# A change to a kernel

A Trainium2 kernel in raw Bass. Each change is traced through the code before it is run; then its result is given, and at the end why.

## The inputs

The reference program's inputs, by name, type and shape:

~~~text
x: float32 [64, 64, 128]
ctx_1024: float32 [64, 64, 128]
mask_BxS2_fk1: float32 [64, 64]
mask_BxS2_ik0: int32 [64, 64]
L0_xattn_Wq: float32 [128, 1024]
L0_xattn_Wk: float32 [128, 1024]
L0_xattn_Wv: float32 [128, 1024]
L0_xattn_Wo: float32 [1024, 128]
L0_ffn_rW1: float32 [128, 512]
L0_ffn_rb1: float32 [512]
L0_ffn_rW2: float32 [512, 512]
L0_ffn_rb2: float32 [512]
L0_ffn_rW3: float32 [512, 8]
L0_ffn_rb3: float32 [8]
L0_ffn_eW1: float32 [8, 128, 512]
L0_ffn_eb1: float32 [8, 512]
L0_ffn_eW2: float32 [8, 512, 128]
L0_ffn_eb2: float32 [8, 128]
L1_xattn_q_w: float32 [128, 128]
L1_xattn_q_b: float32 [128]
L1_xattn_k_w: float32 [128, 128]
L1_xattn_k_b: float32 [128]
L1_xattn_v_w: float32 [128, 128]
L1_xattn_v_b: float32 [128]
L1_ffn_kernel: bfloat16 [128, 128]
L1_ffn_input_scale: float32 [1]
L1_ffn_kernel_scale: float32 [1]
L1_ffn_bias: bfloat16 [128]
L2_xattn_Wq: float32 [128, 128]
L2_xattn_bq: float32 [128]
L2_xattn_Wk: float32 [128, 128]
L2_xattn_bk: float32 [128]
L2_xattn_Wv: float32 [128, 128]
L2_xattn_bv: float32 [128]
L2_xattn_Wo: float32 [128, 128]
L2_xattn_bo: float32 [128]
L2_ffn_router_w: float32 [8, 128]
L2_ffn_w1: float32 [8, 512, 128]
L2_ffn_b1: float32 [8, 512]
L2_ffn_w2: float32 [8, 128, 512]
L2_ffn_b2: float32 [8, 128]
L3_xattn_q_w: float32 [128, 128]
L3_xattn_q_b: float32 [128]
L3_xattn_k_w: float32 [128, 128]
L3_xattn_k_b: float32 [128]
L3_xattn_v_w: float32 [128, 128]
L3_xattn_v_b: float32 [128]
L3_xattn_o_w: float32 [128, 128]
L3_xattn_o_b: float32 [128]
L3_ffn_router_w: float32 [8, 128]
L3_ffn_experts_bias: float32 [8]
L3_ffn_w1: float32 [8, 128, 256]
L3_ffn_w3: float32 [8, 128, 256]
L3_ffn_w2: float32 [8, 256, 128]
L3_ffn_sw1: float32 [1, 128, 256]
L3_ffn_sw3: float32 [1, 128, 256]
L3_ffn_sw2: float32 [1, 256, 128]
~~~

## The kernel

This version passes the check below. Parts that the changes do not touch are left out, as marked.

~~~python
import itertools
from contextlib import ExitStack
import numpy as np
import concourse.bass as bass
from concourse import mybir
F32 = mybir.dt.float32
F32R = mybir.dt.float32r
BF16 = mybir.dt.bfloat16
U32 = mybir.dt.uint32
I32 = mybir.dt.int32
ALU = mybir.AluOpType
ACT = mybir.ActivationFunctionType
AX = mybir.AxisListType.X
P = 128
# ... lines 15 to 23 left out
UTOK = UNIT * P
EXPERTS = 8
# ... lines 26 to 73 left out
    def inside(self, n):
        return self.i is not None or 0 <= self.off < n
# ... lines 76 to 86 left out
    at = u.at(k, c)
# ... lines 88 to 94 left out
        self.bank = [self.banks[:, 512 * n:512 * n + 512] for n in range(8)]
# ... lines 96 to 128 left out
NEWTON_STEPS = 3
# ... lines 130 to 157 left out
    for _ in range(NEWTON_STEPS):
# ... lines 159 to 170 left out
def some_links(links, count):
    for _ in itertools.islice(links, count):
        pass
def norm_scale(core, dve, tiles):
    some_links(norm_links(core, dve, tiles), NORM_LINKS)
def normalize(core, u, out, rstd, sem, k=1, c=0):
    at = u.at(k, c)
    one = slice(at, at + 1) if isinstance(at, int) else bass.ds(at, 1)
    ins = core.nc.vector.tensor_scalar(out, tile_of(core.x, u, k, c), core.mean[:, one], rstd[:, one],
                                       ALU.subtract, ALU.mult)
    if sem is not None:
        ins.then_inc(sem, 1)
def allocate(core, names, stack=None):
    for group in names:
        core.groups[group] = GROUPS[group]
        core.loaded[group] = core.sem("loaded_" + group)
        core.loads[group] = DMA_INC * len(GROUPS[group])
# ... lines 188 to 191 left out
        for name, _, _ in GROUPS[group]:
# ... lines 193 to 195 left out
        for name, shape, _ in GROUPS[group]:
# ... lines 197 to 208 left out
    part = X_PIECES[n]
# ... lines 210 to 216 left out
        ins = core.nc.vector.bn_stats(core.stats[:, t], core.x[:, t])
# ... lines 218 to 220 left out
def wide_attention(core, later):
# ... lines 222 to 224 left out
    GROUP, SLOTS, MASKS, KEPT, LAG = 4, 2, 3, 3, 6
    TOK = GROUP * P
    N_GROUPS = TILES // GROUP
    with ExitStack() as stack:
# ... lines 229 to 257 left out
        normed, pt_made, pt_taken, headed = sem("normed"), sem("pt_made"), sem("pt_taken"), sem("headed")
        ht_taken, made_y, added = sem("ht_taken"), sem("made_y"), sem("added")
# ... lines 260 to 270 left out
        inside = lambda j: 0 <= j < TILES
# ... lines 272 to 274 left out
        with nc.Block() as block:
            @block.sync
            def _(sp):
# ... lines 278 to 289 left out
                for s in range(TILES + LAG):
                    if starts_group(s):
                        g = s // GROUP
                        slot, tiles = g % SLOTS, slice(s, s + GROUP)
# ... lines 294 to 654 left out
    for _ in range(n):
        core.nc.tensor.matmul(bank[:], core.w["route_lower"][:], moving, start=True, stop=True)
DUOS = TILES // 2
def duo_of(buffer, u):
    at = u.at(2, 0)
    span = slice(at, at + 2) if isinstance(at, int) else bass.ds(at, 2)
    return buffer[:, span, :]
def narrow_attention(core, name, over_keys, masked_keys, later=(), early=True):
# ... lines 663 to 670 left out
    with ExitStack() as stack:
# ... lines 672 to 676 left out
        x_t = sb("x_t", [P, 2 * P])
# ... lines 678 to 713 left out
        pt_made, pt_taken, headed = sem("pt_made"), sem("pt_taken"), sem("headed")
        halved, summed, inverted, scaled, normed = sem("halved"), sem("summed"), sem("inverted"), sem("scaled"), sem("normed")
        ht_made, ht_taken, made_y = sem("ht_made"), sem("ht_taken"), sem("made_y")
        based_ready, added, duo_stats_made = sem("based_ready"), sem("added"), sem("duo_stats_made")
        s_bank = core.bank[0:4]
        pt_bank = core.bank[4:6]
        p_bank = core.bank[6]
        h_bank = core.bank[7] if over_keys else core.bank[4]
# ... lines 722 to 726 left out
        with nc.Block() as block:
# ... lines 728 to 818 left out
            def _(dve):
# ... lines 820 to 865 left out
                def take_outputs(f):
                    dve.wait_ge(made_y, f.at(1, 1))
                    dve.wait_ge(based_ready, f.at(1, 1))
                    nc.vector.tensor_tensor(duo_of(core.x, f).rearrange(flat), y_bank[:, 256:512],
                                            based[f.parity][:].rearrange(flat), ALU.add).then_inc(added, 1)
# ... lines 871 to 897 left out
                def body(s):
# ... lines 899 to 911 left out
                    if f.inside(DUOS):
                        pv = h_bank[:, 0:2 * HEADS * (hd + 1)].rearrange("p (n d) -> p n d", d=hd + 1)
                        dve.wait_ge(headed, f.at(2, 2))
# ... lines 915 to 919 left out
                        if not projects:
                            dve.wait_ge(normed, f.at(1, 1))
                            dve.wait_ge(based_ready, f.at(1, 1))
                            nc.vector.tensor_tensor(duo_of(core.x, f), heads[:], based[f.parity][:], ALU.add).then_inc(added, 1)
# ... lines 924 to 931 left out
                def duo_stats(f):
                    dve.wait_ge(added, f.at(1, 1))
# ... lines 934 to 941 left out
            def _(act):
# ... lines 943 to 953 left out
                def take_top(b, n):
                    rows = slice(64 * n, 64 * n + 64)
                    act.wait_ge(top_turned, b.at(2, 1 + n))
                    nc.scalar.copy(top_t[rows], top_bank[n][rows, 0:P]).then_inc(top_taken, 1)
                def body(s):
# ... lines 959 to 961 left out
                    if f.inside(DUOS) and projects and over_keys:
                        act.wait_ge(ht_made, f.at(1, 1))
                        nc.scalar.copy(heads_t[:].rearrange(flat), h_bank[:, 0:256]).then_inc(ht_taken, 1)
                    if p.inside(DUOS):
                        act.wait_ge(xt_made, p.at(1, 1))
                        nc.scalar.copy(x_t[:], p_bank[:, 0:256]).then_inc(xt_taken, 1)
                    if s.inside(DUOS) and not over_keys:
                        normalise(s)
                    def take_probs(t):
                        for n in range(2):
                            act.wait_ge(pt_made, c.at(4, 2 * t + n + 1))
                            if n == 0 and c.past(1):
                                act.wait_ge(headed, c.at(2, -1 + t))
# ... lines 975 to 989 left out
                    if a.inside(DUOS) and not over_keys:
                        act.wait_ge(headed, a.at(1, 1))
                        if a.past(1):
                            act.wait_ge(made_y, a.at(1, 0))
                        nc.scalar.copy(heads_t[:].rearrange("p t g q -> p (t g q)"), h_bank[:, 0:4 * SEQ]).then_inc(ht_taken, 1)
                    if b.inside(DUOS) and not over_keys:
                        take_top(b, 1)
                        if b.past(2):
                            act.wait_ge(headed, b.at(1, -1))
# ... lines 999 to 1008 left out
                    if b.inside(DUOS):
                        if over_keys:
                            act.wait_ge(v_made, b.at(1, 1))
                            if b.past(2):
                                act.wait_ge(headed, b.at(2, -2))
# ... lines 1014 to 1027 left out
            def _(pe):
# ... lines 1029 to 1099 left out
                def outputs(u):
# ... lines 1101 to 1104 left out
                    else:
                        if u.past(1):
                            pe.wait_ge(added, u.at(1, 0))
# ... lines 1108 to 1138 left out
                def attend(u, t):
                    if t == 0:
                        pe.wait_ge(v_taken, u.at(1, 1))
                        if u.past(1):
                            if projects:
                                pe.wait_ge(added, u.at(1, 0))
# ... lines 1145 to 1155 left out
                    ins.then_inc(headed, 1)
                def attend_over_queries(u):
# ... lines 1158 to 1169 left out
                    ins.then_inc(headed, 1)
# ... lines 1171 to 1210 left out
    at = u.at(UNIT, 0)
# ... lines 1212 to 1257 left out
def fp8_product(core):
    nc, w = core.nc, core.w
    with ExitStack() as stack:
# ... lines 1261 to 1273 left out
        y_summed, added, stats_made = sem("y_summed"), sem("added"), sem("stats_made")
# ... lines 1275 to 1278 left out
        with nc.Block() as block:
            @block.vector
            def _(dve):
# ... lines 1282 to 1315 left out
                def stats(u):
                    dve.wait_ge(added, u + 1)
# ... lines 1318 to 1337 left out
            def _(pool):
                arrived(core, pool, "fp8")
                for u in range(UNITS):
                    pool.wait_ge(y_cast, u + 1)
                    if u >= 2:
                        pool.wait_ge(added, u - 1)
# ... lines 1344 to 1347 left out
                    nc.gpsimd.tensor_tensor(x_of(u), x_of(u), y_biased[u % 2][:], ALU.add).then_inc(added, 1)
            @block.scalar
            def _(act):
# ... lines 1351 to 1372 left out
                def take_turned(u):
# ... lines 1374 to 1376 left out
                    nc.scalar.copy(x_qt[u % 2][:], t_bf[u % 2]).then_inc(xt_taken, 1)
# ... lines 1378 to 1411 left out
def unit_stats(core, dve, added, u):
    dve.wait_ge(added, u.at(1, 1))
    dve.wait_ge(added, 1)
# ... lines 1415 to 1426 left out
def sparse_experts(core, name, out=None):
# ... lines 1428 to 1438 left out
    with ExitStack() as stack:
# ... lines 1440 to 1444 left out
        x_t = sb("x_t", [P, UNITS if gated else 2, UTOK])
        logits = sb("logits", [P, TILES, EXPERTS])
        match = sb("match", [P, TILES, EXPERTS])
        best = sb("best", [P, 2, TILES])
        first = sb("first", [P, TILES])
# ... lines 1450 to 1452 left out
        before = sb("before", [P, 2, (TILES + 1) * EXPERTS], BF16)
# ... lines 1454 to 1487 left out
        lt_made, lt_taken, logits_made = sem("lt_made"), sem("lt_taken"), sem("logits_made")
        route, counted, ranked = sem("route"), sem("counted"), sem("ranked")
# ... lines 1490 to 1506 left out
        place = {b: n for n, (routed, b) in enumerate(order) if routed}
        items = lambda n: order[n] if 0 <= n < len(order) else None
        with nc.Block() as block:
            @block.sync
            def _(sp):
# ... lines 1512 to 1514 left out
                for b in range(FILLED):
                    sp.wait_ge(y_taken, place[b] + 1)
# ... lines 1517 to 1532 left out
            def _(dve):
# ... lines 1534 to 1556 left out
                for n2 in range(2):
                    dve.wait_ge(logits_made, UNITS // 2 * (n2 + 1))
# ... lines 1559 to 1581 left out
                dve.wait_ge(ranked, 1)
# ... lines 1583 to 1626 left out
                def stage(b):
                    e = dve.value_load(expert_of[0:1, b:b + 1], min_val=first_e, max_val=first_e + EXPERTS - 1)
                    if b >= STAGED:
                        dve.wait_ge(y_taken, place[b - STAGED] + 1)
# ... lines 1631 to 1654 left out
            def _(act):
                arrived(core, act, name, "route")
                def take_logits(u):
                    act.wait_ge(lt_made, u + 1)
                    if u >= 2:
                        act.wait_ge(logits_made, u - 1)
                    nc.scalar.copy(logits_t[u % 2][:], lt_bank[u % 2][:, 0:P]).then_inc(lt_taken, 1)
                for u in range(UNITS):
# ... lines 1663 to 1665 left out
                    nc.scalar.copy(x_t[:, u if gated else u % 2], core.bank[u % 2][:]).then_inc(xt_taken, 1)
# ... lines 1667 to 1678 left out
                def stage(b):
                    e = act.value_load(expert_of[0:1, b:b + 1], min_val=first_e, max_val=first_e + EXPERTS - 1)
                    if b >= STAGED:
                        act.wait_ge(y_taken, place[b - STAGED] + 1)
# ... lines 1683 to 1688 left out
                for n in range(len(order) + TO_HIDDEN):
                    if items(n):
# ... lines 1691 to 1694 left out
                        nc.scalar.copy(xb_t[b % DEEP][:], turn_bank[b % 2][:, 0:P]).then_inc(turn_taken, 1)
# ... lines 1696 to 1705 left out
            def _(pe):
                arrived(core, pe, "ident", name, "route")
                def make_logits(u):
                    pe.wait_ge(xt_taken, u + 1)
                    if u >= 2:
                        pe.wait_ge(lt_taken, u - 1)
                    for t in range(UNIT):
                        ins = nc.tensor.matmul(lt_bank[u % 2][32 * t:32 * t + 32, 0:P], w[name + "_rw"][:],
                                               x_t[:, u if gated else u % 2, t * P:(t + 1) * P], start=True, stop=True)
                    ins.then_inc(lt_made, 1)
                def turn_logits(u):
                    pe.wait_ge(lt_taken, u + 1)
                    at = u % (UNITS // 2) * P
                    nc.tensor.transpose(logits_bank[2 * u // UNITS][:, at:at + P], logits_t[u % 2][:], w["ident"][:]).then_inc(logits_made, 1)
# ... lines 1720 to 1745 left out
                ins.then_inc(ranked, 1)
# ... lines 1747 to 1785 left out
QUAD = 4
# ... lines 1787 to 1789 left out
class Dispatch:
    def __init__(self, core, stack):
        sb = lambda n, shape, dt=F32: core.sb("moe3_" + n, shape, dt, stack)
        self.xhat = sb("xhat", [P, TILES, ROW])
        self.x_t = sb("x_t", [P, UNITS, UTOK])
        self.logits = [sb(f"logits{n}", [P, QUAD, EXPERTS]) for n in range(2)]
        self.match = sb("match", [P, QUAD, EXPERTS])
        self.best = sb("best", [P, 2, QUAD])
        self.first = sb("first", [P, QUAD])
        self.one_hot = [sb(f"one_hot{n}", [P, 2, QUAD, EXPERTS]) for n in range(2)]
        self.chosen = [sb(f"chosen{n}", [P, QUAD, EXPERTS], BF16) for n in range(2)]
        self.tally = sb("tally", [P, EXPERTS])
        self.seen = [sb(f"seen{n}", [P, EXPERTS], BF16) for n in range(2)]
        self.ranks = sb("ranks", [P, QUAD, EXPERTS])
        self.placed = sb("placed", [P, 2, QUAD, EXPERTS])
        self.pos = sb("pos", [P, 2, QUAD])
# ... lines 1806 to 1809 left out
        self.sent = [core.sem(f"moe3_sent{n}") for n in range(QUAD)]
        self.bumped = core.sem("moe3_bumped")
    def send(self, core, pool, g, k, after):
        nc = core.nc
        tiles = slice(QUAD * g, QUAD * g + QUAD)
        pool.wait_ge(self.slotted, g + 1)
        if k == 1:
            for t in range(QUAD):
                pool.wait_ge(self.sent[t], after * DMA_INC)
            nc.gpsimd.tensor_copy(self.xhat[:, tiles, P].bitcast(U32), core.w["route_dest"][:, 1, tiles]).then_inc(self.bumped, 1)
            pool.wait_ge(self.bumped, g + 2)
        for t in range(QUAD):
            at = QUAD * g + t
            nc.gpsimd.indirect_dma_start(
                core.rows, bass.IndirectOffsetOnAxis(ap=self.slot[:, k, at:at + 1], axis=0), self.xhat[:, at], None
            ).then_inc(self.sent[t], DMA_INC)
# ... lines 1826 to 1831 stand in the diff
BACK_AT = {2: [3, 4], 3: [5], 4: [6, 7], 5: [8], 6: [9, 10], 7: [11], 8: [12], 9: [13], 10: [14], 11: [15]}
BACK_LINKS = {3: 2, 4: 3, 7: 4, 11: 5}
def attention_into_experts(core, d, out):
# ... lines 1835 to 1839 left out
    STEPS_ALL = DUOS + 4
# ... lines 1841 to 1848 left out
    with ExitStack() as stack:
# ... lines 1850 to 1858 left out
        x_t = sb("x_t", [P, 2 * P])
# ... lines 1860 to 1877 left out
        pt_made, pt_taken, headed = sem("pt_made"), sem("pt_taken"), sem("headed")
        inverted, normed = sem("inverted"), sem("normed")
        ht_made, ht_taken, made_y = sem("ht_made"), sem("ht_taken"), sem("made_y")
        based_ready, added, duo_stats_made = sem("based_ready"), sem("added"), sem("duo_stats_made")
# ... lines 1882 to 1884 left out
        quad_normed, row_ready, rt_made, rt_taken = sem("quad_normed"), sem("row_ready"), sem("rt_made"), sem("rt_taken")
        logits_made, logits_taken = sem("logits_made"), sem("logits_taken")
        chosen_made, ranked, rank_taken, seen_made = sem("chosen_made"), sem("ranked"), sem("rank_taken"), sem("seen_made")
        s_bank, pt_bank, p_bank, h_bank = core.bank[0:4], core.bank[4:6], core.bank[6], core.bank[7]
        y_of = lambda t: h_bank[:, 256 + t * P:256 + (t + 1) * P]
        row_of = lambda v: v.rearrange("p (t e) -> p t e", e=EXPERTS)
        LOGITS_AT, RANKS_AT = 288, 320
        small_bank = lambda late: pt_bank[0] if late else h_bank
        rank_of = lambda late: row_of(small_bank(late)[:, RANKS_AT:RANKS_AT + QUAD * EXPERTS])
        inside = lambda u: 0 <= u < DUOS
# ... lines 1895 to 1926 left out
        with nc.Block() as block:
# ... lines 1928 to 1955 left out
            def _(pool):
# ... lines 1957 to 1968 left out
                def add_back(duo):
                    tiles = slice(2 * duo, 2 * duo + 2)
# ... lines 1971 to 1976 left out
                    nc.gpsimd.tensor_tensor(core.x[:, tiles], core.x[:, tiles], y_back[:, 0, tiles], ALU.add).then_inc(back_first, 1)
                    pool.wait_ge(back_first, duo + 1)
                    nc.gpsimd.tensor_tensor(core.x[:, tiles], core.x[:, tiles], y_back[:, 1, tiles], ALU.add).then_inc(back_both, 1)
# ... lines 1980 to 1983 left out
                def add_backs(s):
                    duos = [duo for duo in BACK_AT.get(s, []) if duo >= BACK_BY_POOL]
# ... lines 1986 to 1989 left out
                for s in range(STEPS_ALL):
# ... lines 1991 to 1993 left out
                    if inside(c):
                        if c >= 2:
                            pool.wait_ge(added, c - 1)
# ... lines 1997 to 1999 left out
                        if BACK_AHEAD + c < DUOS:
                            bring_back(BACK_AHEAD + c)
# ... lines 2002 to 2011 stand in the diff
                d.send(core, pool, 6, 1, 14)
                d.send(core, pool, 7, 1, 14)
# ... lines 2014 to 2020 left out
            def _(dve):
# ... lines 2022 to 2030 left out
                def norm_part(g, part):
                    tiles = slice(QUAD * g, QUAD * g + QUAD)
                    even, odd = core.stats[:, tiles, 1], core.stats[:, tiles, 4]
# ... lines 2034 to 2059 left out
                    else:
                        nc.vector.scalar_tensor_tensor(d.shift[:, tiles], mean, -1.0, rstd, ALU.mult, ALU.mult).then_inc(quad_normed, 1)
                NORM_PARTS = 6 + 3 * NEWTON_STEPS
                def norm_of(g):
                    for part in range(NORM_PARTS):
                        norm_part(g, part)
                        yield
                def choose_part(g, part):
                    logits, one_hot = d.logits[g % 2], d.one_hot[g % 2]
                    shape = [P, QUAD, EXPERTS]
                    k = part // 6
# ... lines 2071 to 2077 stand in the diff
                    elif part in (1, 7):
                        mark(nc.vector.tensor_tensor(d.match[:], logits[:], d.best[:, k].unsqueeze(2).to_broadcast(shape), ALU.is_equal))
                    elif part in (2, 8):
                        mark(nc.vector.tensor_tensor(d.match[:], d.match[:], w["route_reverse"][:].unsqueeze(1).to_broadcast(shape), ALU.mult))
                    elif part in (3, 9):
                        mark(nc.vector.tensor_reduce(d.first[:], d.match[:], AX, ALU.max))
                    elif part in (4, 10):
                        mark(nc.vector.tensor_tensor(one_hot[:, k], d.match[:], d.first[:].unsqueeze(2).to_broadcast(shape), ALU.is_equal))
                    elif part == 5:
                        mark(nc.vector.scalar_tensor_tensor(logits[:], one_hot[:, 0], MASKED, logits[:], ALU.mult, ALU.add))
                    else:
                        nc.vector.tensor_tensor(d.apart[:, QUAD * g:QUAD * g + QUAD], d.best[:, 1], d.best[:, 0], ALU.subtract)
                        if g >= 2:
# ... lines 2091 to 2099 stand in the diff
                        yield
                    tally_first(g)
# ... lines 2102 to 2115 stand in the diff
                    mark(nc.vector.tensor_reduce(d.tally[:], d.chosen[g % 2][:].rearrange("p t e -> p e t"), AX, ALU.add))
                def tally_second(g):
                    settled()
                    dve.wait_ge(seen_made, g + 1)
# ... lines 2120 to 2128 stand in the diff
                def take_ranks(g, late):
                    dve.wait_ge(ranked, g + 1)
                    dve.wait_ge(slot_link, slottings[0])
                    nc.vector.tensor_tensor(d.ranks[:], rank_of(late), w["route_region"][:].unsqueeze(1).to_broadcast([P, QUAD, EXPERTS]),
                                            ALU.add).then_inc(rank_taken, 1)
                PLACE_PARTS = 3
                def places_of(g):
                    one_hot = d.one_hot[g % 2]
                    dve.wait_ge(rank_taken, g + 1)
                    slotting(nc.vector.tensor_tensor(d.placed[:], one_hot[:], d.ranks[:].unsqueeze(1).to_broadcast([P, 2, QUAD, EXPERTS]),
                                                     ALU.mult))
                    yield
                    dve.wait_ge(slot_link, slottings[0])
                    slotting(nc.vector.tensor_reduce(d.pos[:].rearrange("p k t -> p (k t)"), d.placed[:].rearrange("p k t e -> p (k t) e"),
                                                     AX, ALU.add))
                    yield
                    dve.wait_ge(slot_link, slottings[0])
                    nc.vector.tensor_copy(d.slot[:, :, QUAD * g:QUAD * g + QUAD], d.pos[:]).then_inc(d.slotted, 1)
                    yield
                def place(g):
                    some_links(places_of(g), PLACE_PARTS)
                def shifts(tiles):
# ... lines 2151 to 2231 left out
                choosing, norming, placing, to_back = (iter(()) for _ in range(4))
                LAST_LINKS = 6
                for s in range(STEPS_ALL):
# ... lines 2235 to 2237 left out
                    def one_of_each():
                        some_links(placing, 1)
                        some_links(choosing, 1)
                        some_links(norming, 1)
                        some_links(to_back, 1)
# ... lines 2243 to 2251 left out
                    if inside(f):
                        dve.wait_ge(made_y, f + 1)
                        dve.wait_ge(based_ready, f + 1)
                        nc.vector.tensor_tensor(pair(core.x, f).rearrange(flat), h_bank[:, 256:512], based[f % 2][:].rearrange(flat),
                                                ALU.add).then_inc(added, 1)
                    one_of_each()
                    if inside(b):
                        shift_down(b, 0)
                        one_of_each()
                        shift_down(b, 1)
                    one_of_each()
                    if inside(f):
                        dve.wait_ge(added, f + 1)
                        nc.vector.bn_stats(core.stats[:, 2 * f], core.x[:, 2 * f])
                        one_of_each()
# ... lines 2267 to 2272 left out
                    if s % 2 == 1 and (s - 5) // 2 in range(QUADS):
                        norming = norm_of((s - 5) // 2)
                    if s in BACK_LINKS:
                        some_links(to_back, NORM_LINKS)
                        to_back = scale_back(BACK_LINKS[s])
                        if s == 3:
# ... lines 2279 to 2296 stand in the diff
                        nc.vector.tensor_tensor(
                            heads[:].rearrange("p t (h d) -> p (t h) d", d=hd), pv[:, :, 0:hd],
                            inverse[:].unsqueeze(2).to_broadcast([P, 2 * HEADS, hd]), ALU.mult).then_inc(normed, 1)
                    one_of_each()
# ... lines 2301 to 2333 stand in the diff
                place(7)
                finish(6)
                finish(7)
# ... lines 2337 to 2381 left out
            def _(act):
                arrived(core, act, name)
                def row(u):
                    act.wait_ge(quad_normed, u // 2 + 1)
                    for t in range(2 * u, 2 * u + 2):
# ... lines 2387 to 2396 stand in the diff
                        act.wait_ge(y_taken, place_at[b - STAGED] + 1)
                    nc.scalar.copy(staged[b % STAGED][:], w["moe3_pack"][:, bass.ds(e, 1), :].rearrange("p a c -> p (a c)")
# ... lines 2399 to 2405 left out
                for s in range(STEPS_ALL):
                    f, c, b, p = s - 4, s - 3, s - 2, s - 1
                    if inside(f):
                        act.wait_ge(ht_made, f + 1)
                        nc.scalar.copy(heads_t[:].rearrange(flat), h_bank[:, 0:256]).then_inc(ht_taken, 1)
                    if inside(p):
                        act.wait_ge(xt_made, p + 1)
                        nc.scalar.copy(x_t[:], p_bank[:, 0:256]).then_inc(xt_taken, 1)
                    def take_probs(t):
                        for n in range(2):
                            act.wait_ge(pt_made, 4 * c + 2 * t + n + 1)
                            if n == 0 and c >= 1:
                                act.wait_ge(headed, 2 * c - 1 + t)
# ... lines 2419 to 2435 left out
                    if inside(s):
# ... lines 2437 to 2439 left out
                        for t in range(2):
                            at = 2 * s + t
# ... lines 2442 to 2452 stand in the diff
                            act.wait_ge(headed, 2 * b - 2)
                        else:
                            act.wait_ge(zeroed, 6)
                        for h2 in range(2):
                            rows = slice(SEQ * h2, SEQ * h2 + SEQ)
# ... lines 2458 to 2467 stand in the diff
                open_gate(4)
# ... lines 2469 to 2475 stand in the diff
                for n in range(TAKEN_EARLY, len(order) + TO_HIDDEN):
                    if item(n) and item(n)[0]:
# ... lines 2478 to 2481 left out
                        nc.scalar.copy(xb_t[b % DEEP][:], turn_bank[b % 2][:, 0:P]).then_inc(turn_taken, 1)
# ... lines 2483 to 2499 left out
            def _(pe):
# ... lines 2501 to 2516 left out
                def heads_back(u):
                    pe.wait_ge(normed, u + 1)
                    for t in range(2):
                        ins = nc.tensor.transpose(h_bank[:, t * P:(t + 1) * P], heads[:, t], w["ident"][:])
# ... lines 2521 to 2530 left out
                def probs_back(u, t):
                    pe.wait_ge(shifted, 2 * u + 1 + t)
                    for n in range(2):
                        if t == 1:
                            pe.wait_ge(pt_taken, 4 * u + 1 + n)
# ... lines 2536 to 2542 stand in the diff
                                                      probs[u % 2][:, t, 2 * f:2 * f + 2].rearrange("p h k -> p (h k)"), w["ident"][:])
                        ins.then_inc(pt_made, 1)
# ... lines 2545 to 2549 left out
                def project(u):
# ... lines 2551 to 2553 left out
                    nc.tensor.matmul(p_bank[:, 0:256], w["attn3_wq"][:], x_t[:], start=True, stop=True).then_inc(projected, 1)
# ... lines 2555 to 2565 left out
                def attend(u, t):
                    if t == 0:
                        pe.wait_ge(v_taken, u + 1)
                        if u >= 1:
                            pe.wait_ge(added, u)
                    for n in range(2):
                        pe.wait_ge(pt_taken, 4 * u + 2 * t + n + 1)
                        for g in range(4):
                            f = 4 * n + g
                            for b in range(2):
                                at = (t * PAIRS + f) * 2 * (hd + 1)
                                ins = nc.tensor.matmul(h_bank[half(b), at:at + 2 * (hd + 1)], probs_t[t][:, f, half(b)],
                                                       v_bd[u % 2][:, t, b, f].rearrange("p h d -> p (h d)"), start=True, stop=True)
                    ins.then_inc(headed, 1)
                def rows_back(u, at):
                    pe.wait_ge(row_ready, u + 1)
# ... lines 2582 to 2592 stand in the diff
                    pe.wait_ge(chosen_made, g + 1)
                    pe.wait_ge(seen_made, g + 1)
                    chosen, seen, out = d.chosen[g % 2], d.seen[g % 2], rank_of(late)
                    nc.tensor.matmul(out, w["route_lower"][:], chosen[:], start=True, stop=False)
                    for t in range(1, QUAD):
                        nc.tensor.matmul(out[:, t:QUAD], w["route_ones"][:], chosen[:, 0:QUAD - t], start=False, stop=False)
                    nc.tensor.matmul(out, w["route_ones"][:], seen[:].unsqueeze(1).to_broadcast([P, QUAD, EXPERTS]),
                                     start=False, stop=True).then_inc(ranked, 1)
                def to_hidden(m):
                    routed, b = item(m)
                    if routed:
                        pe.wait_ge(turn_taken, b + 1)
                        pe.wait_ge(staged_w, b + 1)
                        weights, rhs = staged[b % STAGED][:], xb_t[b % DEEP][:]
                    else:
                        weights, rhs = w["moe3_pack"][:, 0], d.x_t[:, b // UNIT, b % UNIT * P:(b % UNIT + 1) * P]
                    if m >= DEEP:
                        pe.wait_ge(hid_ready, m - DEEP + 1)
                    for k in range(2 * nf):
                        ins = nc.tensor.matmul(hid_bank[m % DEEP][:, k * P:(k + 1) * P], weights[:, k * P:(k + 1) * P], rhs,
                                               start=True, stop=True)
                    ins.then_inc(hid_made, 1)
                def to_output(m):
                    routed, b = item(m)
                    weights = staged[b % STAGED][:] if routed else w["moe3_pack"][:, 0]
                    pe.wait_ge(hid_ready, m + 1)
                    if m >= 2:
                        pe.wait_ge(y_taken, m - 1)
                    for f in range(nf):
                        at = w2_at + f * P
                        ins = nc.tensor.matmul(y_bank[m % 2][:, 0:P], hidden[m % DEEP][:, f], weights[:, at:at + P],
                                               start=(f == 0), stop=(f == nf - 1))
                    ins.then_inc(y_made, 1)
# ... lines 2626 to 2630 left out
                for s in range(STEPS_ALL):
# ... lines 2632 to 2643 left out
                        project(p)
                    if s == 1:
                        keep_warm(core, s_bank[3], 4)
# ... lines 2647 to 2697 stand in the diff
                pe.wait_ge(rank_taken, QUADS)
                pe.wait_ge(seen_made, QUADS + 1)
                nc.tensor.matmul(count_bank[:, 0:EXPERTS], w["route_ones"][:], d.seen[QUADS % 2][:], start=True, stop=True).then_inc(counted, 1)
                for n in range(TAKEN_EARLY, len(order) + TO_OUTPUT):
# ... lines 2702 to 2709 left out
                    if item(n - TO_HIDDEN):
                        to_hidden(n - TO_HIDDEN)
                    if n == TAKEN_EARLY + 1:
                        spell()
                    if item(n - TO_OUTPUT):
                        to_output(n - TO_OUTPUT)
class RingUses:
    def __init__(self, ring):
        self.ring, self.at = ring, {}
# ... lines 2719 to 2741 left out
    def add(self, name, key, count, first=0):
# ... lines 2743 to 2750 left out
SLOTS = 2 * CAPACITY
GROUP = 2
# ... lines 2753 to 2759 left out
def capacity_experts(core):
# ... lines 2761 to 2765 left out
    with ExitStack() as stack:
# ... lines 2767 to 2781 left out
        row, row_inv = sb("row", [P, UNIT]), sb("row_inv", [P, UNIT])
# ... lines 2783 to 2795 left out
        lt_made, lt_taken, logits_made = sem("lt_made"), sem("lt_taken"), sem("logits_made")
# ... lines 2797 to 2802 left out
        with nc.Block() as block:
# ... lines 2804 to 2820 left out
            def _(dve):
# ... lines 2822 to 2840 left out
                def outputs(pair):
                    g, e = 2 * pair // EXPERTS, 2 * pair % EXPERTS
                    dve.wait_ge(outs_made, pair + 1)
                    if g >= 2 and e == 0:
                        last = GROUP * (g - 1) - 1
                        dve.wait_ge(made[uses.bank("output", last, 1)], uses.past("output", last, 1))
# ... lines 2847 to 2859 left out
                def choose(u):
                    logits = small[:, 0:UNIT * EXPERTS].rearrange("p (t e) -> p t e", t=UNIT)
                    dve.wait_ge(logits_made, u + 1)
# ... lines 2863 to 2942 left out
            def _(act):
# ... lines 2944 to 2958 left out
                def rows(name, u, out):
                    for g in range(2):
                        bank = bank_of(name, u, g)
                        nc.scalar.copy(out[g][0:half, :], bank[0:half, :]).then_inc(taken[uses.bank(name, u, g)], 1)
# ... lines 2963 to 2971 left out
                for s in range(STEPS):
# ... lines 2973 to 2978 left out
                    if s + 1 < UNITS:
                        act.wait_ge(transposed, s + 1)
                        nc.scalar.copy(x_high[:], t_bank[:]).then_inc(high_taken, 1)
# ... lines 2982 to 3012 left out
            def _(pe):
# ... lines 3014 to 3090 left out
                for s in range(STEPS):
# ... lines 3092 to 3098 left out
                    if s - 1 in range(UNITS):
# ... lines 3100 to 3106 left out
                        ins.then_inc(logits_made, 1)
# ... lines 3108 to 3164 left out
        core = Core(nc, stack, args)
        small = ["const", "attn1", "moe_const", "route", "dispatch", "fp8", "attn2", "attn3"]
        allocate(core, ["ident"] + small)
        core.rows, core.cleared = nc.dram_tensor("moe3_rows", (SLOT_SPACE, ROW), F32).ap(), core.sem("moe3_cleared")
# ... lines 3169 to 3183 left out
        core.results2 = nc.dram_tensor("moe2_results", (FILLED * P, D), F32).ap()
        core.slot2, core.weight2 = core.sb("moe2_slot", [P, 2, TILES], U32), core.sb("moe2_weight", [P, 2, TILES])
# ... lines 3186 to 3198 left out
def kernel(**inputs):
# ... lines 3200 to 3231 left out
    row = lambda v: np.broadcast_to(v[None, :], (P, v.shape[0]))
# ... lines 3233 to 3298 left out
~~~

## The check

Each version is built for the chip and then run in the instruction-level simulator with its race detector on. The run must end, and the outputs must be finite and agree with the reference within bounds. A version can fail by a data race, a semaphore race, a deadlock, NaN or inf, wrong values, a read of memory that it has not written, or a refusal by the build. The simulator fills memory that was never written with NaN and refuses most reads of bytes that still belong to an earlier tile.

## Change 1, to the kernel above

~~~diff
--- before.py
+++ after.py
@@ -1826,6 +1826,7 @@
 SHARED_FIRST = 26
 TAKEN_EARLY = 15
 LOADS = 16
+SENDS_AT = {11: [(0, 0)], 12: [(0, 1), (1, 0)], 13: [(1, 1), (2, 0)]}
 BACK_AHEAD = 8
 BACK_BY_POOL = 6
 BACK_PARTS = [range(0, 1), range(1, 3), range(3, 6), range(6, 8), range(8, 12), range(12, 16)]
@@ -2002,10 +2003,8 @@
                     if s != 4:
                         add_backs(s)
                     if s >= 11:
-                        g, k = (s - 11) // 2, (s - 11) % 2
-                        d.send(core, pool, g, k, 2 * g + 1)
-                d.send(core, pool, 4, 1, 9)
-                d.send(core, pool, 5, 0, None)
+                        for g, k in SENDS_AT.get(s, [((s - 9) // 2, (s - 9) % 2)]):
+                            d.send(core, pool, g, k, 2 * g + 1)
                 d.send(core, pool, 5, 1, 11)
                 d.send(core, pool, 6, 0, None)
                 d.send(core, pool, 7, 0, None)
@@ -2071,7 +2070,7 @@
                     settled()
                     if part == 0 or part == 6:
                         if part == 0:
-                            dve.wait_ge(logits_taken, 2 * g + 2)
+                            dve.wait_ge(logits_taken, g + 1)
                             if g >= 1:
                                 dve.wait_ge(chosen_made, g)
                         mark(nc.vector.tensor_reduce(d.best[:, k], logits[:], AX, ALU.max))
@@ -2091,9 +2090,6 @@
                             dve.wait_ge(ranked, g - 1)
                         nc.vector.tensor_tensor(d.chosen[g % 2][:], one_hot[:, 0], one_hot[:, 1], ALU.add).then_inc(chosen_made, 1)
                 CHOOSE_PARTS = 12
-                def choose_parts(g, first, last):
-                    for part in range(first, last):
-                        choose_part(g, part)
                 def choice_of(g):
                     for part in range(CHOOSE_PARTS):
                         choose_part(g, part)
@@ -2102,14 +2098,13 @@
                     yield
                     tally_second(g)
                     yield
-                def take_logits(n, tiles, at, bank):
-                    dve.wait_ge(logits_made, n + 1)
-                    g, t = at // QUAD, at % QUAD
+                def take_logits(g, bank):
+                    dve.wait_ge(logits_made, g + 1)
                     if g >= 2:
                         dve.wait_ge(chosen_made, g - 1)
-                    nc.vector.tensor_tensor(d.logits[g % 2][:, t:t + tiles], row_of(bank[:, LOGITS_AT:LOGITS_AT + tiles * EXPERTS]),
-                                            w["moe3_rb"][:].unsqueeze(1).to_broadcast([P, tiles, EXPERTS]), ALU.add
-                                            ).then_inc(logits_taken, tiles // 2)
+                    nc.vector.tensor_tensor(d.logits[g % 2][:], row_of(bank[:, LOGITS_AT:LOGITS_AT + QUAD * EXPERTS]),
+                                            w["moe3_rb"][:].unsqueeze(1).to_broadcast([P, QUAD, EXPERTS]), ALU.add
+                                            ).then_inc(logits_taken, 1)
                 def tally_first(g):
                     dve.wait_ge(chosen_made, g + 1)
                     settled()
@@ -2120,9 +2115,6 @@
                     if g >= 1:
                         dve.wait_ge(ranked, g)
                     nc.vector.tensor_tensor(d.seen[(g + 1) % 2][:], d.seen[g % 2][:], d.tally[:], ALU.add).then_inc(seen_made, 1)
-                def tally(g):
-                    tally_first(g)
-                    tally_second(g)
                 def slotting(ins):
                     slottings[0] += 1
                     ins.then_inc(slot_link, 1)
@@ -2279,18 +2271,15 @@
                             some_links(to_back, NORM_LINKS)
                     one_of_each()
                     if inside(c):
+                        dve.wait_ge(headed, 2 * c + 2)
+                    if s >= 7 and s % 2 == 1:
+                        take_logits((s - 7) // 2, h_bank)
+                        choosing = choice_of((s - 7) // 2)
+                    if s >= 8 and s % 2 == 0:
+                        take_ranks((s - 8) // 2, False)
+                        placing = places_of((s - 8) // 2)
+                    if inside(c):
                         pv = h_bank[:, 0:2 * HEADS * (hd + 1)].rearrange("p (n d) -> p n d", d=hd + 1)
-                        dve.wait_ge(headed, 2 * c + 2)
-                        if s >= 7:
-                            dve.wait_ge(logits_made, s - 6)
-                            if s >= 10 and s % 2 == 0:
-                                dve.wait_ge(ranked, (s - 8) // 2)
-                            take_logits(s - 7, 2, 2 * (s - 7), h_bank)
-                            if s >= 10 and s % 2 == 0:
-                                take_ranks((s - 10) // 2, False)
-                                placing = places_of((s - 10) // 2)
-                            if s % 2 == 0:
-                                choosing = choice_of((s - 8) // 2)
                         nc.vector.reciprocal(inverse[:], pv[:, :, hd]).then_inc(inverted, 1)
                         one_of_each()
                         dve.wait_ge(inverted, c + 1)
@@ -2301,33 +2290,29 @@
                     if s % 2 == 1 or s in BACK_LINKS:
                         for _ in range(LAST_LINKS):
                             one_of_each()
-                some_links(choosing, CHOOSE_PARTS + 2)
+                for _ in range(LAST_LINKS):
+                    one_of_each()
                 multiply(2)
                 multiply(3)
-                some_links(norming, NORM_PARTS)
                 finish(0)
                 finish(1)
-                dve.wait_ge(ranked, 6)
-                take_logits(12, 4, 24, pt_bank[0])
-                take_ranks(5, True)
-                place(5)
+                take_ranks(6, True)
+                place(6)
                 multiply(4)
                 multiply(5)
-                choose_parts(6, 0, 6)
                 finish(2)
                 finish(3)
-                choose_parts(6, 6, CHOOSE_PARTS)
-                tally(6)
-                take_logits(13, 4, 28, pt_bank[1])
+                take_logits(7, pt_bank[1])
+                choosing = choice_of(7)
+                some_links(choosing, 1)
                 multiply(6)
+                some_links(choosing, 1)
                 multiply(7)
-                choose_parts(7, 0, 6)
+                some_links(choosing, 1)
                 finish(4)
+                some_links(choosing, 1)
                 finish(5)
-                take_ranks(6, True)
-                place(6)
-                choose_parts(7, 6, CHOOSE_PARTS)
-                tally(7)
+                some_links(choosing, CHOOSE_PARTS - 2)
                 multiply(8)
                 multiply(9)
                 take_ranks(7, True)
@@ -2387,10 +2372,9 @@
                         ins = nc.scalar.activation(d.xhat[:, t, 0:P], core.x[:, t], ACT.Identity, bias=d.shift[:, t:t + 1],
                                                    scale=core.rstd[:, t:t + 1])
                     ins.then_inc(row_ready, 1)
-                def take_rows(n, first, count):
-                    act.wait_ge(rt_made, n + 1)
-                    at = first % 2 * 2 * P
-                    nc.scalar.copy(d.x_t[:, first // 2, at:at + 2 * P * count], pt_bank[1][:, 0:2 * P * count]).then_inc(rt_taken, 1)
+                def take_rows(g):
+                    act.wait_ge(rt_made, g + 1)
+                    nc.scalar.copy(d.x_t[:, g], pt_bank[1][:]).then_inc(rt_taken, 1)
                 def stage(b):
                     e = act.value_load(known_at[0:1, 0, b:b + 1], min_val=first_e, max_val=first_e + EXPERTS - 1)
                     if b >= STAGED:
@@ -2442,11 +2426,9 @@
                             ins = nc.scalar.activation(xhat[s % 2][:, t], core.x[:, at], ACT.Identity, bias=shift[:, at:at + 1],
                                                        scale=core.rstd[:, at:at + 1])
                         ins.then_inc(xhat_ready, 1)
-                    if 0 <= s - 6 < 12:
+                    if s >= 6 and s % 2 == 0:
                         row(s - 6)
-                    if s == 18:
-                        row(12)
-                        row(13)
+                        row(s - 5)
                     if inside(b):
                         act.wait_ge(v_made, b + 1)
                         if b >= 2:
@@ -2458,10 +2440,8 @@
                             ins = nc.scalar.copy(v_bd[b % 2][rows, :, :, :, h2, 0:hd].rearrange("p t b f d -> p (t b f) d"),
                                                  p_bank[rows, 0:256].rearrange("p (n d) -> p n d", d=hd))
                         ins.then_inc(v_taken, 1)
-                    if 0 <= s - 6 < 12:
-                        take_rows(s - 6, s - 6, 1)
-                    if s == 18:
-                        take_rows(12, 12, 2)
+                    if s >= 6 and s % 2 == 0:
+                        take_rows((s - 6) // 2)
                     if s == STEPS_ALL - 2:
                         for m in range(4):
                             open_gate(m)
@@ -2469,7 +2449,7 @@
                 open_gate(5)
                 row(14)
                 row(15)
-                take_rows(13, 14, 2)
+                take_rows(7)
                 for m in range(6, 13):
                     open_gate(m)
                 act.wait_ge(chosen_made, QUADS)
@@ -2536,7 +2516,7 @@
                         elif u >= 1:
                             pe.wait_ge(pt_taken, 4 * u - 1 + n)
                         if t == 0 and n == 1 and u >= 4:
-                            pe.wait_ge(rt_taken, u - 3)
+                            pe.wait_ge(rt_taken, (u - 2) // 2)
                         for g in range(4):
                             f = 4 * n + g
                             ins = nc.tensor.transpose(pt_bank[n][:, g * P:g * P + P],
@@ -2582,11 +2562,11 @@
                     for t in range(2):
                         ins = nc.tensor.transpose(pt_bank[1][:, at + t * P:at + t * P + P], d.xhat[:, 2 * u + t, 0:P], w["ident"][:])
                     return ins
-                def make_logits(n, first, count, bank):
-                    pe.wait_ge(rt_taken, n + 1)
-                    for t in range(2 * count):
-                        at, to = first % 2 * 2 * P + t * P, LOGITS_AT + t * EXPERTS
-                        ins = nc.tensor.matmul(bank[:, to:to + EXPERTS], d.x_t[:, first // 2, at:at + P],
+                def make_logits(g, bank):
+                    pe.wait_ge(rt_taken, g + 1)
+                    for t in range(QUAD):
+                        to = LOGITS_AT + t * EXPERTS
+                        ins = nc.tensor.matmul(bank[:, to:to + EXPERTS], d.x_t[:, g, t * P:t * P + P],
                                                w["moe3_rw"][:, 0:EXPERTS], start=True, stop=True)
                     ins.then_inc(logits_made, 1)
                 def rank(g, late):
@@ -2647,51 +2627,47 @@
                     if inside(c):
                         attend(c, 0)
                         attend(c, 1)
-                    if 0 <= s - 7 < 12:
-                        make_logits(s - 7, s - 7, 1, h_bank)
-                    if s >= 10 and s % 2 == 0:
-                        rank((s - 10) // 2, False)
+                    if s >= 7 and s % 2 == 1:
+                        if s == STEPS_ALL - 1:
+                            pe.wait_ge(added, DUOS)
+                        make_logits((s - 7) // 2, h_bank)
                     if inside(b):
                         values(b)
+                    if s >= 8 and s % 2 == 0:
+                        rank((s - 8) // 2, False)
                     if inside(p):
                         scores(p)
                     if s == 2:
                         keep_warm(core, core.bank[5], 4)
-                    if 0 <= s - 6 < 12:
-                        rows_back(s - 6, 0).then_inc(rt_made, 1)
-                    if s == 18:
-                        rows_back(12, 0)
-                        rows_back(13, 256).then_inc(rt_made, 1)
+                    if s >= 6 and s % 2 == 0:
+                        rows_back(s - 6, 0)
+                        rows_back(s - 5, 256).then_inc(rt_made, 1)
                     if s == STEPS_ALL - 2:
                         pe.wait_ge(shifted, 2 * DUOS)
                         for m in range(4):
                             to_hidden(m)
-                make_logits(12, 12, 2, pt_bank[0])
                 pe.wait_ge(v_taken, DUOS)
                 pe.wait_ge(added, DUOS)
-                pe.wait_ge(logits_taken, 12)
-                pe.wait_ge(rank_taken, 5)
+                pe.wait_ge(logits_taken, 7)
+                pe.wait_ge(rank_taken, 6)
                 for m in range(2):
                     to_output(m)
                     to_hidden(m + 4)
-                rank(5, True)
+                rank(6, True)
                 rows_back(14, 0)
                 rows_back(15, 256).then_inc(rt_made, 1)
                 for m in range(2, 4):
                     to_output(m)
                     to_hidden(m + 4)
-                make_logits(13, 14, 2, pt_bank[1])
+                make_logits(7, pt_bank[1])
                 for m in range(4, 6):
-                    to_output(m)
-                    to_hidden(m + 4)
-                pe.wait_ge(logits_taken, 14)
-                pe.wait_ge(rank_taken, 6)
-                rank(6, True)
-                for m in range(6, 8):
                     to_output(m)
                     to_hidden(m + 4)
                 pe.wait_ge(rank_taken, 7)
                 rank(7, True)
+                for m in range(6, 8):
+                    to_output(m)
+                    to_hidden(m + 4)
                 to_output(8)
                 to_hidden(12)
                 to_output(9)
~~~

### Trace

Step 1, hunks in order.
- `SENDS_AT` is added; the Pool loop takes its (g, k) list from it. Touches `d.sent`, `d.slotted`, `d.xhat`.
- `choose_part` part 0 waits `logits_taken >= g + 1`, not `2 * g + 2`; `choose_parts` goes.
- `take_logits(g, bank)` takes a whole quad, one increment; `tally` goes.
- In the DVE loop, logits are taken at odd s >= 7 and ranks at even s >= 8, outside `inside(c)`.
- The DVE tail: `some_links(choosing, CHOOSE_PARTS + 2)` and `some_links(norming, NORM_PARTS)` go; six `one_of_each()` come; quad 7 choosing is a generator.
- ACT: `take_rows(g)` copies a full bank of `pt_bank[1]` to `d.x_t[:, g]`; two rows at even s.
- PE: `probs_back` waits `rt_taken >= (u - 2) // 2`; `make_logits(g, bank)` per quad; `rank` moves after `values`; the tail is reordered.

Constants: `DUOS` is TILES // 2 and `STEPS_ALL = DUOS + 4`. The old tail uses tiles 24 and 28 with four tiles each, so TILES = 32, DUOS = 16, QUADS = 8, and s runs 0 to 19.

Step 2, Pool sends. s=11: (0,0). s=12: (0,1),(1,0). s=13: (1,1),(2,0). s=14: (2,1). s=15: (3,0). s=19: (5,0). The tail does (5,1) with 11, then (6,0), (7,0), (6,1), (7,1). Does each k=1 wait match? Before (g,1) each `sent[t]` has had 2g+1 DMAs, so (1,1) waits 3 × 16 with three issued; before (6,1) there are 14. Every send is present once. `pool.wait_ge(self.slotted, g + 1)` for (5,0) at s=19 needs place(5), set on DVE at s=18. Three links finish it within that step and the next. Closed.

Step 3, transposed rows. s=6: PE `rows_back(6 - 6, 0)` and `rows_back(1, 256)` fill 512 columns of `pt_bank[1]`, one bank exactly; ACT `take_rows(0)` waits `rt_made >= 1`. Is the bank free for the next `probs_back`? It runs for duo u = s - 3: s=7 has u=4 and waits rt_taken 1; s=9 has u=6 and waits 2; s=18 has u=15 and waits 6, with quads 0..5 taken by s=16. Closed by `pe.wait_ge(rt_taken, (u - 2) // 2)`. The waits inside `rows_back` are left out.

Step 4, `h_bank` columns 288–319 (logits) and 320–351 (ranks) lie inside the y region 256–511. Can PE write there while y is read? `attend(c)` waits `added >= c`, so the previous duo's y is consumed; at s=19, c=16 is outside, and `pe.wait_ge(added, DUOS)` replaces that wait. Bank collisions: the PSUM page of the Trainium skill says two engines in one bank and quadrant at once raise an error. DVE waits `headed`, then `logits_made` or `ranked`, before reading, and `attend` precedes both. The next `heads_back` waits `normed`, which DVE issues after the takes. No conflict appears in the printed lines.

Step 5, do generators progress far enough mid-run? s=7: choice_of(0) is set after the first `one_of_each` of that tail; then come the one after `reciprocal`, the one after `heads`, and six: 8 resumptions. s=8 has at least five before `take_ranks(0)`: 13, past the 12th, which increments `chosen_made`. At s=18, duo b=16 is outside, so at least four precede the take: 8 + 4 = 12, just enough for rank(5). seen_made is then at least 6 (one initial plus five tallies), as rank(5) asks. The middle holds.

Step 6, the last trip, s=19. c = 16, so `if inside(c)` is false and the `one_of_each` after `reciprocal` is skipped.

`norming = norm_of(7)` is set here, since (19 - 5) // 2 = 7. `NORM_PARTS = 6 + 3 * NEWTON_STEPS` = 15. Resumptions afterwards: one before the `inside(c)` block, one after it, six from `if s % 2 == 1 ...: range(LAST_LINKS)`, and six from the new tail loop. That is 1 + 1 + 6 + 6 = 14. `some_links(norming, 1)` takes exactly one element through `islice`, so parts 0..13 run and part 14 does not.

Step 7, does part 14 matter? The final `else` writes `d.shift` and does `.then_inc(quad_normed, 1)`. One increment per quad is what `act.wait_ge(quad_normed, u // 2 + 1)` expects, so it belongs to the final part. The removed `some_links(norming, NORM_PARTS)` used to drain the rest. Nothing printed in the new tail after its loop of `one_of_each()` resumes `norming`. The bodies of `multiply` and `finish` are left out; the printed tail gives them no generator. So quad_normed ends at 7.

ACT's `row(14)` waits for 14 // 2 + 1 = 8 and never passes. Hence no row_ready for 14, PE stops in `rows_back(14, 0)` at `pe.wait_ge(row_ready, u + 1)`, `make_logits(7, ...)` never runs, and DVE's `take_logits(7, pt_bank[1])` waits `logits_made >= 8` for ever.

Step 8, the other generator on the same trip. choice_of(6) is set at s=19 after the first of those resumptions, so it gets 1 + 6 + 6 = 13. It has 12 parts, then `tally_first`, then `tally_second`: 14. `tally_second(6)` is not reached, and `choosing = choice_of(7)` drops the generator. seen_made stays at 1 + 6 = 7, while `rank(7, True)` waits 8 and `tally_second(7)` waits 8. This is a second, independent stall. rank(6) asks only seen_made 7 and chosen_made 7; part 11 of quad 6 is resumption 12, so that one passes.

Step 9, remaining tail. `pe.wait_ge(logits_taken, 7)` and `rank_taken, 6` are met: quads 0..6 at s=7..19, ranks 0..5 at s=8..18. Whether `values(b)` now ahead of `rank` depends on ACT work behind `row` is in left-out lines; it would be another stall, not another kind of fault.

Step 10, weighing. Buffer reuse and bank order close in the printed lines. The two one-short counts at s=19 are fixed by program text, so they hold on every schedule. ACT waiting for quad_normed 8, then PE and DVE behind it, is met first; the missing tally would block next. The forecast is a hang; the left-out bodies of `multiply` and `finish` are the only doubt.

Verdict before the run: it deadlocks (chance of passing: 4 in 100).

### Result

The version deadlocked.

~~~text
DeadlockException: Deadlock detected!
simulate(): machine quiescent with 20 timeline(s) still parked — deadlock:
  core 0 I-19110: parked on SemWait { wait: SyncWait { sync_type: semaphore, id: 126, ant_name: Some("moe3_sent0"), wait_mode: sem_ge_imm, wait_value: Some(256), wait_reg: None }, receive_overhead_ns: 0 }
  core 0 I-20779: parked on SemWait { wait: SyncWait { sync_type: semaphore, id: 125, ant_name: Some("moe3_slotted"), wait_mode: sem_ge_imm, wait_value: Some(8), wait_reg: None }, receive_overhead_ns: 8 }
  core 0 I-22407: parked on SemWait { wait: SyncWait { sync_type: semaphore, id: 231, ant_name: Some("moe3_y_made"), wait_mode: sem_ge_imm, wait_value: Some(3), wait_reg: None }, receive_overhead_ns: 7 }
  core 0 I-23628: parked on SemWait { wait: SyncWait { sync_type: semaphore, id: 185, ant_name: Some("attn3_quad_normed"), wait_mode: sem_ge_imm, wait_value: Some(8), wait_reg: None }, receive_overhead_ns: 8 }
[cut]
~~~

## Trying a fix

Steps 6 to 8 found it: `attn3_quad_normed` parked at 8 is `row(14)`; `moe3_slotted` at 8 is the Pool send behind it. The repair must exhaust `norming` and quad 6's `choosing`; draining both right before `multiply(2)` depends on no resumption count. The message is cut.

~~~diff
--- before.py
+++ after.py
@@ -2293,4 +2293,6 @@
                 for _ in range(LAST_LINKS):
                     one_of_each()
+                some_links(choosing, CHOOSE_PARTS + 2)
+                some_links(norming, NORM_PARTS)
                 multiply(2)
                 multiply(3)
~~~

The drains run the fifteenth norm part and `tally_second(6)`, so `quad_normed` and `seen_made` both reach 8. The latter tally waits only for `ranked` 6, given at s=18, so no cycle arises. The printed waits of the tail close for quads 6 and 7. The risk is a race or stall that the hang hid, in the left-out bank assignments or in `multiply` and `finish`; it weighs less than the exact counts. Chance of passing: 86 in 100.

The patched version passed the check.

The run confirms that draining both generators ends the hang; the patched version was not run on a chip. It supplies the missing parts and cures the fault. The interleaving stays, except for at most the last part of each generator. By the counts, one more pass of the new tail loop would also do; that was not run. The forecast's "waits only for `ranked` 6" is false: `tally_second(6)` also waits for `seen_made` 7. The two drains were not tested apart.

## Why change 1 failed

A wait passes only when its increments are issued, which the code shows. Before the change, `some_links(norming, NORM_PARTS)` and `some_links(choosing, CHOOSE_PARTS + 2)` drained the generators whatever had been resumed earlier. A chip would hang as well, since no engine issues the missing increment; the Trainium skill's page on debugging hangs names unsatisfiable semaphore waits as a cause (not run).

The trace in hindsight. Steps 6 and 7 decided it, and their count of resumptions holds.

Step 7 is false in "DVE's `take_logits(7, pt_bank[1])` waits `logits_made >= 8` for ever": `finish(2)` comes earlier in DVE's tail, and PE stops with two outputs made, so the printed wait for `y_made` 3 is likely there.

Step 3 is false in "The waits inside `rows_back` are left out": its one wait, `pe.wait_ge(row_ready, u + 1)`, is printed, and step 7 quotes it.

Step 4 is false at s = 19 in "DVE waits `headed`, then `logits_made`": that wait stands under `inside(c)`, so only `logits_made` remains.

Step 8's second shortfall is real in the failing code but was not reached in that run; the patched version drains it too. Its pass settles, for the simulator, step 9's doubt about `values(b)` and step 10's about `multiply` and `finish`.

To carry over. When a change replaces a full drain of a generator with a fixed number of single resumptions, count them from the trip that makes the generator, above all the last trip with its skipped branches, against the generator's length, and check which semaphore increments sit in the parts that would be left over.
